# A change to a kernel

A Trainium2 kernel in raw Bass. Each change is traced through the code before it is run; then its result is given, and at the end why.

## The inputs

The reference program's inputs, by name, type and shape:

~~~text
x: float32 [100000, 128]
src: int32 [50000]
dst: int32 [50000]
edge_attr_10: float32 [50000, 10]
edge_weight: float32 [50000]
L0_gnn_W1_l: float32 [128, 128]
L0_gnn_b1_l: float32 [128]
L0_gnn_W1_r: float32 [128, 128]
L0_gnn_W2_l: float32 [128, 128]
L0_gnn_b2_l: float32 [128]
L0_gnn_W2_r: float32 [128, 128]
L1_gnn_Wl: float32 [4, 128, 128]
L1_gnn_Wr: float32 [4, 128, 128]
L1_gnn_b: float32 [4, 128]
L2_gnn_W0: float32 [128, 128]
L2_gnn_b0: float32 [128]
L2_gnn_W1: float32 [128, 128]
L2_gnn_b1: float32 [128]
L2_gnn_att: float32 [4, 32]
L2_gnn_scale: float32 [128]
L2_gnn_offset: float32 [128]
L3_gnn_Wq: float32 [128, 128]
L3_gnn_bq: float32 [128]
L3_gnn_Wk: float32 [128, 128]
L3_gnn_bk: float32 [128]
L3_gnn_Wv: float32 [128, 128]
L3_gnn_bv: float32 [128]
L3_gnn_We: float32 [128, 10]
L3_gnn_Wskip: float32 [128, 128]
L3_gnn_bskip: float32 [128]
L3_gnn_gamma: float32 [128]
L3_gnn_beta: float32 [128]
~~~

## The kernel

This version passes the check below. Parts that the changes do not touch are left out, as marked.

~~~python
from contextlib import ExitStack
import concourse.bass as bass
from concourse import mybir
F32 = mybir.dt.float32
I32 = mybir.dt.int32
U8 = mybir.dt.uint8
BF16 = mybir.dt.bfloat16
F16 = mybir.dt.float16
ALU = mybir.AluOpType
ACT = mybir.ActivationFunctionType
AX_X = mybir.AxisListType.X
P = 128
RPP = 4
GROUP = P * RPP
# ... lines 15 to 29 left out
    def at(self, r, n):
        before = len([x for x in self.rounds if x < r]) * self.per_round
        return (n + before) * self.step + (self.step == 1)
def gnn_kernel(nc, io, out):
# ... lines 34 to 41 left out
    TAILP = (N - UNITS * UNIT - GROUP) // RPP
    assert UNITS * UNIT + GROUP + TAILP * RPP == N and 0 < TAILP <= P
    BLOCKS = -(-E // BLOCK)
    BLOCKS += BLOCKS % 2
    PAIRS = BLOCKS // 2
# ... lines 47 to 54 left out
    SAGE, GAT, TR = "sage", "gat", "tr"
    dram = {n: nc.dram_tensor(n, [N, D], F32).ap() for n in ("node_a", "node_b", "node_x", "agg0", "agg1")}
    x_in, node_a, node_b, node_x = io["x"], dram["node_a"], dram["node_b"], dram["node_x"]
    agg = [dram["agg0"], dram["agg1"]]
    w1 = [io["L1_gnn_Wl"][k] for k in range(4)]
    v1 = [io["L1_gnn_Wr"][k] for k in range(4)]
    c1 = [io["L1_gnn_b"][k:k + 1, :] for k in range(4)]
    def row(v):
        return v.unsqueeze(0)
    ROUNDS = [
        (SAGE, "norm", x_in, None, node_a, io["L0_gnn_W1_l"], io["L0_gnn_W1_r"], row(io["L0_gnn_b1_l"])),
        (SAGE, "norm_ln", node_a, x_in, node_x, io["L0_gnn_W2_l"], io["L0_gnn_W2_r"], row(io["L0_gnn_b2_l"])),
        (SAGE, "relu", node_x, None, node_a, w1[0], v1[0], c1[0]),
        (SAGE, "relu", node_a, None, node_b, w1[1], v1[1], c1[1]),
        (SAGE, "relu", node_b, None, node_a, w1[2], v1[2], c1[2]),
        (SAGE, "relu_ln", node_a, node_x, node_b, w1[3], v1[3], c1[3]),
        (GAT, "gat", node_b, node_b, node_x, None, io["L2_gnn_W1"], row(io["L2_gnn_b1"])),
        (TR, "tr", node_x, None, node_a, None, io["L3_gnn_Wskip"], row(io["L3_gnn_bskip"])),
    ]
# ... lines 74 to 79 stand in the diff
    all_dense = list(range(NR))
    all_store = list(range(NR + 1))
    tails = {k: [r for r in range(NR) if ROUNDS[r][1] == k] for k in ("norm", "norm_ln", "relu", "relu_ln", "gat", "tr")}
    norm_rounds = tails["norm"] + tails["norm_ln"]
    t1_rounds = tails["norm_ln"] + tails["gat"]
    ln_rounds = sorted(tails["norm_ln"] + tails["relu_ln"] + tails["gat"] + [R_OUT])
    res_rounds = sorted(tails["norm_ln"] + tails["relu_ln"] + tails["gat"])
    with ExitStack() as ctx:
        def sb(name, shape, dt=F32):
            return ctx.enter_context(nc.sbuf_tensor(name, shape, dt))
        def sb2(name, shape, dt=F32):
            return [sb(f"{name}{k}", shape, dt) for k in range(2)]
        def sem(name):
            return ctx.enter_context(nc.semaphore(name))
        def edge_stage(name, rounds, step=1):
            return Stage([sem(f"{name}{k}") for k in range(2)], rounds, PAIRS, step)
# ... lines 96 to 101 left out
        ident = sb("ident", [P, P])
# ... lines 103 to 108 left out
        unit_end = [sb(f"unit_end{t}", [1, PAIRS + 1], I32) for t in range(2)]
# ... lines 110 to 186 left out
        h_in, agg_in, res_in = sb2("h_in", [P, RPP, P]), sb2("agg_in", [P, RPP, P]), sb2("res_in", [P, RPP, P])
        h_t = sb2("h_t", [P, RPP, P])
        total, t2 = sb2("total", [P, RPP, P]), sb2("t2", [P, RPP, P])
        t1, sq = ([zeros[:, (2 * n + k) * GROUP:(2 * n + k + 1) * GROUP].rearrange("p (j f) -> p j f", j=RPP)
                   for k in range(2)] for n in range(2))
        h_out = sb2("h_out", [P, RPP, P])
        small = sb2("small", [P, 6, RPP])
        small2 = sb2("small2", [P, 6, RPP])
        spark = sb("spark", [1, 2])
        st6, mv = sb2("st6", [P, RPP, 6]), sb2("mv", [P, RPP, 2])
        pe_bank = [ctx.enter_context(nc.psum_tensor(f"edge_bank{k}", [P, BLOCK], F32)) for k in range(4)]
        ht_bank = [ctx.enter_context(nc.psum_tensor(f"ht_bank{k}", [P, GROUP], F32)) for k in range(2)]
        o_bank = [ctx.enter_context(nc.psum_tensor(f"o_bank{k}", [P, GROUP], F32)) for k in range(2)]
# ... lines 200 to 218 left out
        gidx_ready = Stage([sem(f"gidx_ready{q}") for q in range(2)], all_edges, PAIRS + 1)
# ... lines 220 to 241 left out
        agg_loaded = unit_stage("agg_loaded", all_store, 16)
# ... lines 243 to 246 left out
        sum_ready = unit_stage("sum_ready", all_dense)
        sq_ready = unit_stage("sq_ready", norm_rounds)
        ss_ready = unit_stage("ss_ready", norm_rounds)
        nrm_ready = unit_stage("nrm_ready", norm_rounds)
        t1_ready = unit_stage("t1_ready", t1_rounds)
        t2_ready = unit_stage("t2_ready", ln_rounds)
        var_ready = unit_stage("var_ready", ln_rounds)
        sd_ready = unit_stage("sd_ready", ln_rounds)
        gvar_ready = unit_stage("gvar_ready", tails["gat"])
        gsd_ready = unit_stage("gsd_ready", tails["gat"])
        grs_ready = unit_stage("grs_ready", tails["gat"])
        gln_ready = unit_stage("gln_ready", tails["gat"])
        rs_ready = unit_stage("rs_ready", ln_rounds)
        out_ready = unit_stage("out_ready", all_store)
        stored = unit_stage("stored", all_store, 16)
        hot_ready = unit_stage("hot_ready", [R_TR])
        bn_ready = unit_stage("bn_ready", [R_TR])
# ... lines 264 to 266 left out
        class Steps:
            def __init__(self, dve, semaphore, base, count, iteration, per=None):
                per = count if per is None else per
# ... lines 270 to 279 left out
                assert self.n == self.count
        def unit_rows(t):
            return t[0:UNITS * UNIT].rearrange("(u h p j) f -> u h p (j f)", h=2, p=P, j=RPP)
        def group_dram(t, u, s):
            if isinstance(u, int):
                first = u * UNIT + s * GROUP
                p = width(u, s)
                return t[first:first + p * RPP].rearrange("(p j) f -> p (j f)", j=RPP)
            return unit_rows(t)[bass.ds(u, 1), s].rearrange("o p f -> (o p) f")
        def width(u, s):
            return TAILP if isinstance(u, int) and u == UNITS and s == 1 else P
        def flat(t, p=P):
            return t[0:p].rearrange("p j f -> p (j f)")
        def bc_rows(t, p):
            return t[0:p].unsqueeze(1).to_broadcast([p, RPP, P])
        def order(r):
# ... lines 296 to 301 stand in the diff
                lo = eng.value_load(end[0:1, bass.ds(i, 1)], min_val=0, max_val=UNITS - 3)
                hi = eng.value_load(end[0:1, bass.ds(i + 1, 1)], min_val=0, max_val=UNITS - 3)
                with eng.If(lo < hi):
                    with eng.Fori(lo, hi) as u:
                        unit(u)
            edge_pair(PAIRS - 1)
            before_units(PAIRS)
            lo = eng.value_load(end[0:1, PAIRS - 1:PAIRS], min_val=0, max_val=UNITS - 3)
            with eng.Fori(lo, UNITS - 2) as u:
                unit(u)
            for u in range(UNITS - 2, UNITS + 1):
                unit(u)
        def out_units(eng, out_unit):
            twos = (UNITS - 2) // 2
            with eng.Fori(0, twos) as n:
                out_unit(2 * n, 0)
# ... lines 318 to 324 left out
        while at_zero < N:
            big_zero.append((at_zero, min(P, (N - at_zero) // RPP), RPP))
            at_zero += big_zero[-1][1] * RPP
# ... lines 328 to 334 left out
        def _(sp):
# ... lines 336 to 346 left out
            for r in range(NR):
                _, _, _, _, _, wl, wr, b = ROUNDS[r]
                if wl is not None:
# ... lines 350 to 366 left out
            for t in range(2):
                if t == 1:
                    for n in range(2):
                        for q in range(2):
                            sp.wait_ge(rec_out[q], (n + 1) * PAIRS * CPB * 16)
# ... lines 372 to 386 left out
            for r in range(NR):
                kind, tail, h_of, res_of, _, _, _, _ = ROUNDS[r]
# ... lines 389 to 394 left out
                def edge_pair(i, r=r, kind=kind):
                    if kind == GAT:
                        load_weights(i, 1)
                        if not (isinstance(i, int) and i == PAIRS - 1):
                            load_weights(i + 1, 0)
                    if kind == TR and not (isinstance(i, int) and i == PAIRS - 1):
                        load_attr(i + 1)
# ... lines 402 to 414 left out
                def load_h(u, r=r, h_of=h_of):
                    for s in range(2):
                        sp.wait_ge(htp_ready[s], htp_ready.at(r, u))
                        sp.sem_inc(sp_turn, 1)
                        sp.dma_start(flat(h_in[s], width(u, s)), group_dram(h_of, u, s)).then_inc(h_loaded[s], 16)
                def unit(u, r=r, res_of=res_of):
                    for s in range(2):
                        sp.wait_ge(sum_ready[s], sum_ready.at(r, u))
                        sp.sem_inc(sp_turn, 1)
                        sp.dma_start(flat(agg_in[s], width(u, s)), group_dram(agg[order(r)], u, s)).then_inc(agg_loaded[s], 16)
                    if res_of is not None:
                        for s in range(2):
                            sp.wait_ge(t2_ready[s], t2_ready.at(r, u))
                            sp.sem_inc(sp_turn, 1)
                            sp.dma_start(flat(res_in[s], width(u, s)), group_dram(res_of, u, s)).then_inc(res_loaded[s], 16)
                    if not isinstance(u, int) or u + 2 <= UNITS:
                        load_h(u + 2)
                if kind == TR:
                    load_attr(0)
                if kind == GAT:
# ... lines 435 to 437 left out
                schedule(sp, r, edge_pair, before_units, unit)
# ... lines 439 to 442 left out
            def out_unit(u, turn):
                for s in range(2):
                    sp.wait_ge(t2_ready[s], t2_ready.at(r, u))
                    sp.sem_inc(sp_turn, 1)
                    sp.dma_start(flat(agg_in[s], width(u, s)), group_dram(node_x, u, s)).then_inc(agg_loaded[s], 16)
# ... lines 448 to 453 left out
        def _(pool):
            pool.memset(ident[:], 0.0).then_inc(prep_pool, 1)
# ... lines 456 to 460 left out
            pool.affine_select(out=ident[:], in_=ident[:], compare_op=ALU.not_equal, fill=1.0, base=0,
# ... lines 462 to 466 left out
            for n in range(2):
                with pool.Fori(0, PAIRS) as i:
                    for q in range(2):
                        pool.wait_ge(slot_ready[q], n * PAIRS + i + 2)
# ... lines 471 to 476 left out
            for r in range(NR):
                kind, _, h_of, _, _, _, _, _ = ROUNDS[r]
# ... lines 479 to 481 left out
                def gathers(q, r=r, kind=kind, h_of=h_of):
# ... lines 483 to 485 left out
                    if kind == TR:
# ... lines 487 to 493 left out
                def next_gathers(q, n, r=r):
                    pool.wait_ge(gt_ready[q], gt_ready.at(r, n - 1))
                    pool.wait_ge(gidx_ready[q], gidx_ready.at(r, n))
# ... lines 497 to 503 left out
                for q in range(2):
                    pool.wait_ge(gidx_ready[q], gidx_ready.at(r, 1))
                    gathers(q)
                if kind in STAGGERED:
                    for q in range(2):
                        next_gathers(q, 2)
                    with pool.Fori(0, PAIRS - 2) as i:
# ... lines 511 to 513 left out
                    for n in (PAIRS - 1, PAIRS):
# ... lines 515 to 517 left out
                with pool.Fori(0, PAIRS - 1) as i:
                    for step, q in ((gathers, 0), (gathers, 1), (scatters, 0), (scatters, 1)):
                        if step == gathers:
                            pool.wait_ge(gt_ready[q], gt_ready.at(r, i + 1))
                            pool.wait_ge(gidx_ready[q], gidx_ready.at(r, i + 2))
# ... lines 523 to 527 left out
                for q in range(2):
                    pool.wait_ge(sidx_ready[q], sidx_ready.at(r, PAIRS))
                    pool.wait_ge(y_ready[q], y_ready.at(r, PAIRS))
                    scatters(q)
        @block.tensor
        def _(pe):
            pe.wait_ge(prep_pool, 8)
            pe.wait_ge(loaded, 16 * len(LOADS))
            for name, bank, col in PREP_W:
                pe.transpose(bank[:, col:col + P], natural[name][:], ident[:]).then_inc(prep_pe, 1)
            pe.transpose(pe_bank[3][0:EDIM, 0:P], we_nat[:], ident[:]).then_inc(prep_pe, 1)
            pe.wait_ge(att_ready, 1)
            pe.matmul(o_bank[0][:, 0:P], natural["W0"][:], att_rep[:], start=True, stop=True)
            pe.matmul(o_bank[0][:, P:P + 1], att_rep[:], cols[:, C_B0:C_B0 + 1], start=True, stop=True,
                      skip_group_check=True).then_inc(prep_pe, 1)
            pe.wait_ge(prep_act, 9)
            def transposed(tables, semaphore):
                for t, bank in tables:
                    for k in range(CPB):
                        last = pe.transpose(bank[:, k * BLOCKS:(k + 1) * BLOCKS], t[:, k * P:(k + 1) * P],
                                            ident[0:BLOCKS, 0:BLOCKS])
                last.then_inc(semaphore, 1)
            pe.wait_ge(last_start, 1)
            pe.transpose(pe_bank[0][0:1, 0:BLOCKS], carry_col[:], ident[0:BLOCKS, 0:BLOCKS]).then_inc(last_start_t, 1)
            pe.wait_ge(first_start, 1)
            pe.transpose(pe_bank[1][0:BLOCKS, 0:1], carry_row[:, 0:BLOCKS], ident[0:1, 0:1]).then_inc(first_start_t, 1)
            for t in range(2):
                pe.wait_ge(tab_ready, t + 1)
                pe.transpose(pe_bank[1][0:1, 0:BLOCKS], key_f[:, 0:1], ident[0:BLOCKS, 0:BLOCKS])
                transposed([(otherc_f, ht_bank[0]), (keyc_f, ht_bank[1]), (scat_f, o_bank[1])]
# ... lines 558 to 560 left out
                for n in range(2):
                    pe.wait_ge(sort_ready, n + 1)
                    pe.wait_ge(tab_used, 1)
                    transposed([(rec_f[:, :, 0] if n else other_f, ht_bank[0]), (rec_f[:, :, 1] if n else key_f, ht_bank[1]),
                                (rec_f[:, :, 2] if n else wt_f, o_bank[1]), (digit_f, pe_bank[0])], sort_t)
# ... lines 566 to 569 left out
                    for m in range(2):
                        for first in range(0, width_n, P):
                            last = min(first + P, width_n)
                            pe.matmul(rank[m][:, first:last], no_ones[:], no_ones[:, 0:last - first], start=first == 0, stop=False,
                                      skip_group_check=True)
                    with pe.Fori(0, BLOCKS) as b:
                        for k in range(CPB):
                            pe.wait_ge(hot, (b + loop) * CPB + k + 1)
                            for m in range(2):
                                count = pe.matmul(rank[m][:, 0:width_n], all_ones[:], onehot[k][:, 0:width_n], start=False,
                                                  stop=False, skip_group_check=True)
                            count.then_inc(counted[k], 1)
                    loop += BLOCKS
                    def earlier(k):
                        pe.matmul(rank[k % 2][:, 0:width_n], before_ones[:], onehot[k][:, 0:width_n], start=False, stop=False,
                                  skip_group_check=True).then_inc(ranked, 1)
                    def the_rest(k, more):
                        pe.matmul(rank[k % 2][:, 0:width_n], rest_ones[:], onehot[k][:, 0:width_n], start=False, stop=False,
                                  skip_group_check=True).then_inc(counted[k], 1)
                        if more:
                            pe.matmul(rank[k % 2][:, 0:width_n], all_ones[:], onehot[(k + 1) % CPB][:, 0:width_n], start=False,
                                      stop=False, skip_group_check=True)
# ... lines 592 to 601 left out
                    pe.matmul(rank[1][:, 0:width_n], all_ones[:], onehot[0][:, 0:width_n], start=False, stop=False,
                              skip_group_check=True)
                    with pe.Fori(0, BLOCKS - 1) as b:
# ... lines 605 to 607 left out
            for r in range(NR):
                kind, tail = ROUNDS[r][0:2]
                def sage_pair(i, r=r):
                    for q in range(2):
                        pe.wait_ge(gathered[q], gathered.at(r, i + 1))
                        pe.wait_ge(run_ready[q], run_ready.at(r, i))
                        for k in range(CPB):
                            last = pe.transpose(pe_bank[q][:, k * P:(k + 1) * P], gath[q][:, k, :], ident[:])
                        last.then_inc(gt_ready[q], 1)
                    for q in range(2):
                        pe.wait_ge(run_ready[q], run_ready.at(r, i + 1))
                        pe.wait_ge(y_ready[q], y_ready.at(r, i))
                        for k in range(CPB):
                            last = pe.matmul(pe_bank[2 + q][:, k * P:(k + 1) * P], run[q][:, k * P:(k + 1) * P],
                                             w_l[r][:], start=True, stop=True, skip_group_check=True)
                        last.then_inc(yp_ready[q], 1)
                def rows_out(i, q, r):
                    pe.wait_ge(sums_ready[q], sums_ready.at(r, i + 1))
                    for k in range(CPB):
                        pe.transpose(pe_bank[q][:, k * P:(k + 1) * P], num[q][:, k * P:(k + 1) * P], ident[:])
                    for k in range(CPB):
                        last = pe.matmul(pe_bank[2 + q][:, k * HEADS:(k + 1) * HEADS], den[q][:, k * P:(k + 1) * P],
                                         head_pick[:], start=True, stop=True, skip_group_check=True)
                    last.then_inc(yp_ready[q], 1)
                def gat_front(i, q, r=r):
                    pe.wait_ge(gathered[q], gathered.at(r, i + 1))
                    pe.wait_ge(y_ready[q], y_ready.at(r, i))
                    for k in range(CPB):
                        last = pe.transpose(pe_bank[q][:, k * P:(k + 1) * P], gath[q][:, k, :], ident[:])
# ... lines 637 to 640 left out
                def tr_front(i, q, r=r):
# ... lines 642 to 644 left out
                    for k in range(CPB):
                        pe.transpose(pe_bank[q][:, k * P:(k + 1) * P], gath[q][:, k, :], ident[:])
                    for k in range(CPB):
                        last = pe.transpose(pe_bank[2 + q][:, k * P:(k + 1) * P], gath_d[q][:, k, :], ident[:])
# ... lines 649 to 651 left out
                    for k in range(CPB):
                        last = pe.transpose(pe_bank[q][0:EDIM, k * P:(k + 1) * P], attr[q][:, k, :], ident[:])
# ... lines 654 to 658 left out
                def gat_pair(i, r=r):
                    for q in range(2):
                        rows_out(i, q, r)
                        if not (isinstance(i, int) and i == PAIRS - 1):
                            gat_front(i + 1, q)
                def tr_score(i, q, r=r):
                    pe.wait_ge(prod_ready[q], prod_ready.at(r, i + 1))
                    pe.matmul(pe_bank[q][:], score_ones[:], prod[q][:], start=True, stop=True).then_inc(score_ready[q], 1)
                def tr_values(i, q, r=r):
                    pe.matmul(pe_bank[2 + q][:], wv_t[:], gsrc_t[q][:], start=True, stop=False)
                    pe.matmul(pe_bank[2 + q][:], we_t[:], attr_t[q][:], start=False, stop=True).then_inc(val_ready[q], 1)
                def tr_pair(i, r=r):
                    more = not (isinstance(i, int) and i == PAIRS - 1)
                    tr_front(i, 1)
                    rows_out(i, 0, r)
                    tr_score(i, 1)
                    tr_values(i, 1)
                    if more:
                        tr_front(i + 1, 0)
                    rows_out(i, 1, r)
# ... lines 679 to 685 stand in the diff
                        pe.wait_ge(ht_ready[s], ht_ready.at(r, u))
                        if tail == "tr" and not (isinstance(u, int) and u == 0):
                            pe.wait_ge(bn_ready[s], bn_ready.at(r, u - 1))
                        for j in range(RPP):
                            last = pe.transpose(ht_bank[s][:, j * P:j * P + p], h_in[s][0:p, j, :], ident[0:p, 0:p])
                        last.then_inc(htp_ready[s], 1)
# ... lines 692 to 705 stand in the diff
                        for s in range(2):
                            p = width(u, s)
                            pe.wait_ge(out_ready[s], out_ready.at(r, u + 1))
                            if not isinstance(u, int) or u + 1 <= UNITS:
                                pe.wait_ge(ht_ready[s], ht_ready.at(r, u + 2))
                            for j in range(RPP):
                                last = pe.transpose(ht_bank[s][:, j * P:j * P + p], h_out[s][0:p, j, :], ident[0:p, 0:p])
                            last.then_inc(hot_ready[s], 1)
                if kind == GAT:
                    for q in range(2):
                        gat_front(0, q)
                if kind == TR:
                    tr_front(0, 0)
                    tr_score(0, 0)
                    tr_values(0, 0)
                front(0)
                schedule(pe, r, {SAGE: sage_pair, GAT: gat_pair, TR: tr_pair}[kind], lambda i: None, unit)
            r = R_OUT
            def out_front(u):
                for s in range(2):
                    p = width(u, s)
                    pe.wait_ge(h_loaded[s], h_loaded.at(r, u + 1))
                    pe.wait_ge(ht_ready[s], ht_ready.at(r, u))
                    for j in range(RPP):
                        last = pe.transpose(ht_bank[s][:, j * P:j * P + p], h_in[s][0:p, j, :], ident[0:p, 0:p])
                    last.then_inc(htp_ready[s], 1)
                for s in range(2):
                    p = width(u, s)
                    pe.wait_ge(ht_ready[s], ht_ready.at(r, u + 1))
                    pe.wait_ge(t2_ready[s], t2_ready.at(r, u))
                    for j in range(RPP):
                        last = pe.transpose(o_bank[s][0:p, j * P:(j + 1) * P], h_t[s][:, j, 0:p], ident[:])
# ... lines 738 to 742 left out
        def _(act):
# ... lines 744 to 753 left out
            act.activation(w_att[:], o_bank[0][:, 0:P], ACT.Copy).then_inc(prep_act, 1)
            act.activation(cols[:, C_BATT:C_BATT + 1], o_bank[0][:, P:P + 1], ACT.Copy).then_inc(prep_act, 1)
            act.wait_ge(tables_done, 1)
            for r in range(NR):
                kind, tail, _, _, h_to, _, _, _ = ROUNDS[r]
                act.wait_ge(keep_in, 16 * len([x for x in keep_loads if x <= r]))
                def sage_pair(i, r=r):
# ... lines 761 to 799 left out
                def gat_pair(i, r=r):
                    more = not (isinstance(i, int) and i == PAIRS - 1)
# ... lines 802 to 808 left out
                def tr_pair(i, r=r):
                    more = not (isinstance(i, int) and i == PAIRS - 1)
                    tr_gathered(i, 1)
                    exponentials(i, 0, r)
                    tr_keys(i, 1)
                    if more:
                        tr_gathered(i + 1, 0)
                    exponentials(i, 1, r)
                    if more:
                        tr_keys(i + 1, 0)
                def store(u, s, r, h_to):
                    act.wait_ge(out_ready[s], out_ready.at(r, u + 1))
                    act.dma_start(group_dram(h_to, u, s), flat(h_out[s], width(u, s))).then_inc(stored[s], 16)
                def front(u, r=r):
                    for s in range(2):
                        p = width(u, s)
                        act.wait_ge(htp_ready[s], htp_ready.at(r, u + 1))
# ... lines 826 to 831 stand in the diff
                        front(u + 1)
                    if tail in ("norm", "norm_ln"):
# ... lines 834 to 842 stand in the diff
                            act.wait_ge(sum_ready[s], sum_ready.at(r, u + 1))
# ... lines 844 to 855 stand in the diff
                        for s in range(2):
                            p = width(u, s)
                            act.wait_ge(ss_ready[s], ss_ready.at(r, u + 1))
                            act.activation(small[s][0:p, 1, :], small[s][0:p, 0, :], ACT.Sqrt).then_inc(nrm_ready[s], 1)
                    if tail == "gat":
                        for s in range(2):
                            p = width(u, s)
                            act.wait_ge(gvar_ready[s], gvar_ready.at(r, u + 1))
                            act.activation(small[s][0:p, 1, :], small[s][0:p, 0, :], ACT.Sqrt).then_inc(gsd_ready[s], 1)
                        for s in range(2):
                            p = width(u, s)
                            act.wait_ge(grs_ready[s], grs_ready.at(r, u + 1))
                            act.wait_ge(out_ready[s], out_ready.at(r, u))
                            for j in range(RPP):
                                last = act.activation(t2[s][0:p, j, :], t1[s][0:p, j, :], ACT.Identity,
                                                      scale=small[s][0:p, 2, j:j + 1], bias=small2[s][0:p, 0, j:j + 1])
                            last.then_inc(gln_ready[s], 1)
                    if tail in ("norm_ln", "relu_ln", "gat"):
# ... lines 874 to 879 left out
                def roots(u, s, r):
                    p = width(u, s)
                    act.wait_ge(var_ready[s], var_ready.at(r, u + 1))
                    act.activation(small[s][0:p, 4, :], small[s][0:p, 3, :], ACT.Sqrt).then_inc(sd_ready[s], 1)
                def normalised(u, s, r, of=t2, turn=0):
                    p = width(u, s)
                    act.wait_ge(rs_ready[s], rs_ready.at(r, u + 1))
                    act.wait_ge(stored[s], stored.at(r, u))
                    for j in range(RPP):
                        last = act.activation(h_out[s][0:p, j, :], of[s][0:p, j, :], ACT.Identity,
                                              scale=small2[s][0:p, 2 + 2 * turn, j:j + 1],
                                              bias=small2[s][0:p, 3 + 2 * turn, j:j + 1])
                    last.then_inc(out_ready[s], 1)
# ... lines 893 to 898 left out
                if kind == TR:
                    fetch(ACT.Exp, 2 * PAIRS + 1)
                    tr_front(0, 0)
                if kind == GAT:
# ... lines 903 to 905 left out
                front(0)
                schedule(act, r, {SAGE: sage_pair, GAT: gat_pair, TR: tr_pair}[kind], lambda i: None, unit)
# ... lines 908 to 911 left out
            def out_front(u):
                for s in range(2):
                    p = width(u, s)
                    act.wait_ge(htp_ready[s], htp_ready.at(r, u + 1))
                    act.wait_ge(mm_ready[s], mm_ready.at(r, u))
                    act.activation(h_t[s][:, :, 0:p], ht_bank[s][:].rearrange("p (j n) -> p j n", j=RPP)[:, :, 0:p],
                                   ACT.Identity, scale=bn_work[:, 4:5], bias=bn_work[:, 5:6]).then_inc(ht_ready[s], 1)
            def out_unit(u, turn):
# ... lines 920 to 923 left out
                for s in range(2):
                    normalised(u, s, r, (t2, total)[turn], turn)
# ... lines 926 to 932 left out
        def _(dve):
# ... lines 934 to 965 left out
            for part in range(3):
                done(dve.tensor_copy(b_low[:], b_rep[:]))
                done(dve.tensor_copy(b_wide[:], b_low[:]))
                if part == 0:
                    done(dve.tensor_scalar(b_parts[:], b_wide[:], ident[0:3, 0:1], None, ALU.mult))
                else:
                    done(dve.scalar_tensor_tensor(b_parts[:], b_wide[:], ident[0:3, part:part + 1], b_parts[:], ALU.mult, ALU.add))
# ... lines 973 to 979 left out
            def build_tables(t):
# ... lines 981 to 1012 left out
                dve.tensor_copy(idx[t][:, 0:BLOCKS, 2 * CPB:3 * CPB], by_block(o_bank[1]))
                if t == 0:
                    dve.tensor_copy(inv[:], by_block(pe_bank[0]))
                end = unit_end[t][0:1, 1:PAIRS + 1]
# ... lines 1017 to 1023 left out
            for n_pass in range(2):
# ... lines 1025 to 1033 left out
                for c, bank in enumerate((ht_bank[0], ht_bank[1], o_bank[1])):
# ... lines 1035 to 1039 left out
                with dve.Fori(0, BLOCKS) as b:
# ... lines 1041 to 1049 left out
                def place_pair(i, final):
                    for q in range(2):
                        b = 2 * i + q
                        for k in range(CPB):
                            dve.wait_ge(hot, (b + loop) * CPB + k + 1)
                            dve.wait_ge(placed, (b + n_pass * BLOCKS) * CPB + k + 1)
                            if k == 0:
                                dve.wait_ge(slot_ready[1 - q], i + q + n_pass * PAIRS + 1)
# ... lines 1058 to 1065 left out
                        dve.wait_ge(rec_out[q], (i + n_pass * PAIRS) * CPB * 16)
# ... lines 1067 to 1071 left out
                with dve.Fori(0, PAIRS - 1) as i:
                    place_pair(i, False)
                place_pair(PAIRS - 1, True)
# ... lines 1075 to 1077 left out
            done(dve.tensor_copy(wt_f[:], rec_f[:, :, 2]))
            build_tables(1)
            dve.wait_ge(prep_act, 9)
            for stage in Stage.every:
                for s in range(2):
                    if stage.step == 1:
                        dve.sem_inc(stage[s], 1)
            dve.sem_inc(fetched, 1)
            dve.sem_inc(edge_steps, 1)
            dve.sem_inc(unit_steps, 1)
            dve.sem_inc(tables_done, 1)
            esteps, usteps = 1, 1
            for r in range(NR):
                kind, tail = ROUNDS[r][0:2]
                eper = {SAGE: 0, GAT: 2 * 8, TR: 2 * 6}[kind]
                uper = {"norm": 2 * 2, "norm_ln": 2 * 5, "relu": 0, "relu_ln": 2 * 3, "gat": 2 * 8, "tr": 0}[tail]
                dve.wait_ge(keep_in, 16 * len([x for x in keep_loads if x <= r]))
                for q in range(2):
                    dve.wait_ge(gathered[q], gathered.at(r, 0))
                    dve.tensor_copy(g_idx[q][:], idx[order(r)][:, q, 0:2 * CPB]).then_inc(gidx_ready[q], 1)
                def next_gather(i, q, r):
                    dve.wait_ge(gathered[q], gathered.at(r, i + 1))
                    if ROUNDS[r][0] == TR:
                        dve.wait_ge(gathered_d[q], gathered_d.at(r, i + 1))
                    dve.tensor_copy(g_idx[q][:], idx[order(r)][:, bass.ds(2 * i + 2 + q, 1), 0:2 * CPB].rearrange("p o k -> p (o k)")
                                    ).then_inc(gidx_ready[q], 1)
                def next_scatter(i, q, r):
                    dve.wait_ge(scattered[q], scattered.at(r, i))
                    dve.tensor_copy(s_idx[q][:], idx[order(r)][:, bass.ds(2 * i + q, 1), 2 * CPB:3 * CPB].rearrange("p o k -> p (o k)")
                                    ).then_inc(sidx_ready[q], 1)
                def keep_of(i, q):
                    return keep[:, bass.ds((2 * i + q) * BLOCK, BLOCK)]
                def sage_pair(i, r=r):
                    for q in range(2):
                        next_gather(i, q, r)
                        dve.wait_ge(gt_ready[q], gt_ready.at(r, i + 1))
                        dve.wait_ge(yp_ready[q], yp_ready.at(r, i))
                        dve.wait_ge(run_ready[1 - q], run_ready.at(r, i + q))
# ... lines 1116 to 1129 left out
                def sums(i, q, r, st, values, bias_col, weighted_by):
                    before = 1 - q
                    dve.wait_ge(exp_ready[q], exp_ready.at(r, i + 1))
                    if weighted_by is not None:
# ... lines 1134 to 1162 left out
                def rows_done(i, q, st, r=r):
                    divided_rows(i, q, r, st)
                    next_scatter(i, q, r)
                    if not (isinstance(i, int) and i == PAIRS - 1):
# ... lines 1167 to 1174 left out
                def gat_pair(i, r=r, base=esteps + 6, per=eper):
                    more = not (isinstance(i, int) and i == PAIRS - 1)
# ... lines 1177 to 1200 left out
                def tr_pair(i, r=r, base=esteps, per=eper):
# ... lines 1202 to 1208 left out
                    if not (isinstance(i, int) and i == PAIRS - 1):
# ... lines 1210 to 1212 left out
                def statistics(st, s, p, of):
                    for j in range(RPP):
                        last = dve.bn_stats(st6[s][0:p, j, :], of[0:p, j, :])
                    st.done(last)
                    dve.sem_inc(dve_turn, 1)
                    for j in range(RPP):
                        last = dve.bn_aggr(mv[s][0:p, j, :], st6[s][0:p, j, :])
                    st.done(last)
                def layer_norm(st, u, r, of=t2, turn=0):
                    for s in range(2):
                        p = width(u, s)
                        statistics(st, s, p, of[s])
                        dve.tensor_scalar(small[s][0:p, 3, :], mv[s][0:p, :, 1], LN_EPS, None, ALU.add).then_inc(var_ready[s], 1)
                    for s in range(2):
                        p = width(u, s)
                        scale = small2[s][0:p, 2 + 2 * turn, :]
                        dve.wait_ge(sd_ready[s], sd_ready.at(r, u + 1))
                        st.done(dve.reciprocal(scale, small[s][0:p, 4, :]))
                        dve.scalar_tensor_tensor(small2[s][0:p, 3 + 2 * turn, :], mv[s][0:p, :, 0], -1.0, scale,
# ... lines 1232 to 1243 stand in the diff
                            p = width(u, s)
                            dve.wait_ge(sq_ready[s], sq_ready.at(r, u + 1))
                            dve.tensor_reduce(small[s][0:p, 0, :], sq[s][0:p], AX_X, ALU.add).then_inc(ss_ready[s], 1)
                        for s in range(2):
                            p = width(u, s)
                            dve.wait_ge(nrm_ready[s], nrm_ready.at(r, u + 1))
                            st.done(dve.tensor_scalar(small[s][0:p, 2, :], small[s][0:p, 1, :], 1e-12, None, ALU.max))
                            st.done(dve.reciprocal(small[s][0:p, 5, :], small[s][0:p, 2, :]))
                            if tail == "norm":
                                dve.wait_ge(stored[s], stored.at(r, u))
                                for j in range(RPP):
                                    last = dve.tensor_scalar(h_out[s][0:p, j, :], total[s][0:p, j, :], small[s][0:p, 5, j:j + 1],
                                                             0.0, ALU.mult, ALU.max)
                                last.then_inc(out_ready[s], 1)
                            else:
                                dve.wait_ge(t1_ready[s], t1_ready.at(r, u + 1))
                                dve.wait_ge(res_loaded[s], res_loaded.at(r, u + 1))
                                dve.wait_ge(out_ready[s], out_ready.at(r, u))
                                for j in range(RPP):
                                    last = dve.scalar_tensor_tensor(t2[s][0:p, j, :], t1[s][0:p, j, :], small[s][0:p, 5, j:j + 1],
                                                                    res_in[s][0:p, j, :], ALU.mult, ALU.add)
                                last.then_inc(t2_ready[s], 1)
                    if tail == "relu_ln":
                        for s in range(2):
                            p = width(u, s)
# ... lines 1269 to 1275 stand in the diff
                            p = width(u, s)
                            dve.wait_ge(t1_ready[s], t1_ready.at(r, u + 1))
                            statistics(st, s, p, t1[s])
                            dve.tensor_scalar(small[s][0:p, 0, :], mv[s][0:p, :, 1], 1e-9, None, ALU.add).then_inc(gvar_ready[s], 1)
                        for s in range(2):
                            p = width(u, s)
                            dve.wait_ge(gsd_ready[s], gsd_ready.at(r, u + 1))
                            st.done(dve.reciprocal(small[s][0:p, 2, :], small[s][0:p, 1, :]))
                            dve.scalar_tensor_tensor(small2[s][0:p, 0, :], mv[s][0:p, :, 0], -1.0, small[s][0:p, 2, :],
                                                     ALU.mult, ALU.mult).then_inc(grs_ready[s], 1)
                        for s in range(2):
                            p = width(u, s)
                            dve.wait_ge(res_loaded[s], res_loaded.at(r, u + 1))
                            st.mark(dve.tensor_tensor(res_in[s][0:p], res_in[s][0:p], bc_rows(offset_bc, p), ALU.add))
                        for s in range(2):
                            p = width(u, s)
                            dve.wait_ge(gln_ready[s], gln_ready.at(r, u + 1))
                            st.done(dve.tensor_tensor(t2[s][0:p], t2[s][0:p], bc_rows(scale_bc, p), ALU.mult))
                            dve.tensor_tensor(t2[s][0:p], t2[s][0:p], res_in[s][0:p], ALU.add).then_inc(t2_ready[s], 1)
                    if tail in ("norm_ln", "relu_ln", "gat"):
                        for s in range(2):
                            dve.wait_ge(t2_ready[s], t2_ready.at(r, u + 1))
                        layer_norm(st, u, r)
                    if tail == "tr":
                        for s in range(2):
                            p = width(u, s)
                            g = 2 * u + s
                            dve.wait_ge(hot_ready[s], hot_ready.at(r, u + 1))
                            place = bn_stat[:, g, :] if isinstance(u, int) else bn_stat[:, bass.ds(g, 1), :].rearrange("p o c -> p (o c)")
                            dve.bn_stats(place, ht_bank[s][:].rearrange("p (j n) -> p j n", j=RPP)[:, :, 0:p]).then_inc(bn_ready[s], 1)
                    st.end()
                if kind == GAT:
# ... lines 1308 to 1314 stand in the diff
                dve.wait_ge(bn_ready[s], bn_ready.at(R_TR, UNITS + 1))
            done(dve.bn_aggr(bn_work[:, 0:2], bn_stat[:].rearrange("p g c -> p (g c)")))
            done(dve.tensor_scalar(bn_work[:, 2:3], bn_work[:, 1:2], 1e-5, None, ALU.add))
            dve.sem_inc(bn_var, 1)
            dve.wait_ge(prep_act, 10)
            done(dve.reciprocal(bn_work[:, 6:7], bn_work[:, 3:4]))
            done(dve.tensor_tensor(bn_work[:, 4:5], cols[:, C_GAMMA:C_GAMMA + 1], bn_work[:, 6:7], ALU.mult))
            done(dve.tensor_tensor(bn_work[:, 7:8], bn_work[:, 0:1], bn_work[:, 4:5], ALU.mult))
            done(dve.tensor_tensor(bn_work[:, 5:6], cols[:, C_BETA:C_BETA + 1], bn_work[:, 7:8], ALU.subtract))
            dve.sem_inc(bn_coef, 1)
            r = R_OUT
            oper = 2 * 3
            def out_unit(u, turn):
                st = Steps(dve, unit_steps, usteps, oper, u)
                of = (t2, total)[turn]
                for s in range(2):
                    p = width(u, s)
                    dve.wait_ge(mm_ready[s], mm_ready.at(r, u + 1))
                    dve.wait_ge(agg_loaded[s], agg_loaded.at(r, u + 1))
                    dve.wait_ge(out_ready[s], out_ready.at(r, u - 1))
                    dve.tensor_tensor(flat(of[s], p), o_bank[s][0:p, :], flat(agg_in[s], p), ALU.add).then_inc(t2_ready[s], 1)
                for s in range(2):
                    dve.wait_ge(t2_ready[s], t2_ready.at(r, u + 1))
# ... lines 1338 to 1344 left out
def kernel(**inputs):
# ... lines 1346 to 1350 left out
    for name in _INS:
        a = _np.ascontiguousarray(inputs[name])
        arrays[f"in_{name}_dram"] = a
        io[name] = nc.dram_tensor(f"in_{name}_dram", a.shape, mybir.dt.from_np(a.dtype), kind="ExternalInput").ap()
    out = nc.dram_tensor("out_0_dram", inputs["x"].shape, F32, kind="ExternalOutput").ap()
# ... lines 1356 to 1358 left out
~~~

## The check

Each version is built for the chip and then run in the instruction-level simulator with its race detector on. The run must end, and the outputs must be finite and agree with the reference within bounds. A version can fail by a data race, a semaphore race, a deadlock, NaN or inf, wrong values, a read of memory that it has not written, or a refusal by the build. The simulator fills memory that was never written with NaN and refuses most reads of bytes that still belong to an earlier tile. The race detector takes semaphore waits and drains, with what follows from them, as order. Queue order serves between TensorE's matmuls and transposes, except in the row-tile case below; on another engine it does not order a compute instruction's write after an earlier compute instruction's read, whatever the distance. It also counts as data races, when nothing orders them, two engines on one PSUM bank and 32-partition quadrant, reads included; two matmuls from different row tiles of one tiling mode into one bank and quadrant; and two Pool instructions in which different Q7 cores both read or both write the same 16 partitions, the cores being counted from each operand's start partition. A wait on an engine's compute instruction covers its earlier compute instructions. Most reads of SBUF or PSUM bytes last written under another tensor's name are refused, padding included.

## Change 1, to the kernel above

~~~diff
--- before.py
+++ after.py
@@ -74,6 +74,7 @@
     NR = len(ROUNDS)
     STAGGERED = (GAT, TR,)
     R_GAT, R_TR, R_OUT = 6, 7, 8
+    SUM_ON_PE = ("norm_ln", "relu", "relu_ln", "gat", "tr")
     sage_rounds = [r for r in range(NR) if ROUNDS[r][0] == SAGE]
     soft_rounds = [R_GAT, R_TR]
     all_edges = list(range(NR))
@@ -296,6 +297,11 @@
             return 1 if ROUNDS[r][0] == GAT else 0
         def schedule(eng, r, edge_pair, before_units, unit):
             end = unit_end[order(r)]
+            if unit is None:
+                with eng.Fori(0, PAIRS - 1) as i:
+                    edge_pair(i)
+                edge_pair(PAIRS - 1)
+                return
             with eng.Fori(0, PAIRS - 1) as i:
                 edge_pair(i)
                 before_units(i)
@@ -679,7 +685,9 @@
                     if more:
                         tr_score(i + 1, 0)
                         tr_values(i + 1, 0)
-                def front(u, r=r, tail=tail):
+                bank_read = {"norm": sum_ready, "norm_ln": t1_ready, "relu": out_ready, "relu_ln": t2_ready, "gat": t1_ready,
+                             "tr": out_ready}[tail]
+                def front(u, r=r, tail=tail, bank_read=bank_read):
                     for s in range(2):
                         p = width(u, s)
                         pe.wait_ge(h_loaded[s], h_loaded.at(r, u + 1))
@@ -692,14 +700,22 @@
                     for s in range(2):
                         p = width(u, s)
                         pe.wait_ge(ht_ready[s], ht_ready.at(r, u + 1))
-                        pe.wait_ge(sum_ready[s], sum_ready.at(r, u))
+                        pe.wait_ge(bank_read[s], bank_read.at(r, u))
                         pe.matmul(o_bank[s][0:p, :], ones_parts[:, 0:p], b_parts[:, r, :].unsqueeze(1).to_broadcast([3, RPP, P]),
                                   start=True, stop=False, skip_group_check=True)
                         for j in range(RPP):
                             last = pe.matmul(o_bank[s][0:p, j * P:(j + 1) * P], h_t[s][:, j, 0:p], w_r[r][:],
-                                             start=False, stop=j == RPP - 1, skip_group_check=True)
+                                             start=False, stop=j == RPP - 1 and tail not in SUM_ON_PE, skip_group_check=True)
                         last.then_inc(mm_ready[s], 1)
+                def add_aggregate(u, r=r):
+                    for s in range(2):
+                        p = width(u, s)
+                        pe.wait_ge(agg_loaded[s], agg_loaded.at(r, u + 1))
+                        pe.matmul(o_bank[s][0:p, :], ident[0:p, 0:p], flat(agg_in[s], p), start=False, stop=True,
+                                  skip_group_check=True).then_inc(sum_ready[s], 1)
                 def unit(u, r=r, tail=tail):
+                    if tail in SUM_ON_PE:
+                        add_aggregate(u)
                     if not isinstance(u, int) or u + 1 <= UNITS:
                         front(u + 1)
                     if tail == "tr":
@@ -826,6 +842,10 @@
                         act.wait_ge(mm_ready[s], mm_ready.at(r, u))
                         act.activation(h_t[s][:, :, 0:p], ht_bank[s][:].rearrange("p (j n) -> p j n", j=RPP)[:, :, 0:p],
                                        ACT.Copy).then_inc(ht_ready[s], 1)
+                def summed(s, p, tail=tail):
+                    if tail in SUM_ON_PE:
+                        return o_bank[s][0:p, :].rearrange("p (j f) -> p j f", j=RPP)
+                    return total[s][0:p]
                 def unit(u, r=r, tail=tail, h_to=h_to):
                     ahead = not isinstance(u, int) or u + 1 <= UNITS
                     if ahead and tail != "gat":
@@ -834,9 +854,9 @@
                         for s in range(2):
                             p = width(u, s)
                             act.wait_ge(sum_ready[s], sum_ready.at(r, u + 1))
-                            act.activation(sq[s][0:p], total[s][0:p], ACT.Square).then_inc(sq_ready[s], 1)
+                            act.activation(sq[s][0:p], summed(s, p), ACT.Square).then_inc(sq_ready[s], 1)
                             if tail == "norm_ln":
-                                act.activation(t1[s][0:p], total[s][0:p], ACT.Relu).then_inc(t1_ready[s], 1)
+                                act.activation(t1[s][0:p], summed(s, p), ACT.Relu).then_inc(t1_ready[s], 1)
                     if tail in ("relu", "tr"):
                         for s in range(2):
                             p = width(u, s)
@@ -844,12 +864,12 @@
                             act.wait_ge(stored[s], stored.at(r, u))
                             if tail == "tr":
                                 act.wait_ge(hot_ready[s], hot_ready.at(r, u))
-                            act.activation(h_out[s][0:p], total[s][0:p], ACT.Relu).then_inc(out_ready[s], 1)
+                            act.activation(h_out[s][0:p], summed(s, p), ACT.Relu).then_inc(out_ready[s], 1)
                     if tail == "gat":
                         for s in range(2):
                             p = width(u, s)
                             act.wait_ge(sum_ready[s], sum_ready.at(r, u + 1))
-                            act.activation(t1[s][0:p], total[s][0:p], ACT.Relu).then_inc(t1_ready[s], 1)
+                            act.activation(t1[s][0:p], summed(s, p), ACT.Relu).then_inc(t1_ready[s], 1)
                     if ahead and tail == "gat":
                         front(u + 1)
                     if tail in ("norm", "norm_ln"):
@@ -1232,12 +1252,11 @@
                                                  ALU.mult, ALU.mult).then_inc(rs_ready[s], 1)
                 def unit(u, r=r, tail=tail, base=usteps, per=uper):
                     st = Steps(dve, unit_steps, base, per, u)
-                    for s in range(2):
+                    for s in range(2 if tail == "norm" else 0):
                         p = width(u, s)
                         dve.wait_ge(mm_ready[s], mm_ready.at(r, u + 1))
                         dve.wait_ge(agg_loaded[s], agg_loaded.at(r, u + 1))
-                        if r not in ln_rounds:
-                            dve.wait_ge(out_ready[s], out_ready.at(r, u))
+                        dve.wait_ge(out_ready[s], out_ready.at(r, u))
                         dve.tensor_tensor(flat(total[s], p), o_bank[s][0:p, :], flat(agg_in[s], p), ALU.add).then_inc(sum_ready[s], 1)
                     if tail in ("norm", "norm_ln"):
                         for s in range(2):
@@ -1269,7 +1288,7 @@
                             dve.wait_ge(res_loaded[s], res_loaded.at(r, u + 1))
                             dve.wait_ge(sum_ready[s], sum_ready.at(r, u + 1))
                             dve.wait_ge(out_ready[s], out_ready.at(r, u))
-                            dve.scalar_tensor_tensor(flat(t2[s], p), flat(total[s], p), 0.0, flat(res_in[s], p), ALU.max,
+                            dve.scalar_tensor_tensor(flat(t2[s], p), o_bank[s][0:p, :], 0.0, flat(res_in[s], p), ALU.max,
                                                      ALU.add).then_inc(t2_ready[s], 1)
                     if tail == "gat":
                         for s in range(2):
@@ -1308,7 +1327,7 @@
                     gat_first()
                 if kind == TR:
                     tr_first()
-                schedule(dve, r, {SAGE: sage_pair, GAT: gat_pair, TR: tr_pair}[kind], lambda i: None, unit)
+                schedule(dve, r, {SAGE: sage_pair, GAT: gat_pair, TR: tr_pair}[kind], lambda i: None, None if tail == "relu" else unit)
                 esteps += eper * PAIRS
                 usteps += uper * (UNITS + 1)
             for s in range(2):
~~~

### Trace

1. The hunks, in order.
 - `SUM_ON_PE` names every tail but "norm".
 - `schedule` with `unit is None` runs edge pairs only.
 - PE `front` waits on `bank_read` instead of `sum_ready` before it writes `o_bank[s]`.
 - The `w_r` matmuls leave the group open; `add_aggregate` adds `agg_in[s]` through `ident` and increments `sum_ready[s]`.
 - ACT `summed` picks `o_bank[s]` or `total[s]` for `sq`, `t1` and `h_out`.
 - DVE keeps its sum only for "norm".
 - relu_ln reads `o_bank[s]` for `t2`.
 - DVE gets `None` for relu rounds.

2. Legality of the new matmul. Stationary is `ident[0:p, 0:p]`, moving is `flat(agg_in[s], p)` = [p, 512] fp32, output `o_bank[s][0:p, :]` = 2048 bytes, one bank. `ident` is written by Pool and PE waits `prep_pool, 8`. For the last tail unit p = TAILP and only partitions 0..p-1 of `agg_in` enter, the same rows the DMA loads. No unwritten row meets a zero of `ident`.

3. Does the add accumulate rather than overwrite? The bias matmul with `start=True` covers [0:p] and 512 columns; the four `w_r` matmuls and the add use `start=False` over the same partitions. The Trainium skill (PSUM) says a matmul without `first_mm` adds where the bit is set. Sage, GAT and TR pairs between `front(u)` and `add_aggregate(u)` write `pe_bank`, and transposes write `ht_bank`, so no other printed start touches `o_bank[s]`. Every operand starts at partition 0, so there is no row tile at a different start. The sum is bias + root term + aggregate.

4. Who frees the bank inside a round? norm_ln: ACT reads for `sq`, then for `t1`; `t1_ready` sits on the second read. relu and tr: the only reader increments `out_ready`. relu_ln: the DVE read increments `t2_ready`. gat: the ACT read increments `t1_ready`. With `at` for step 1, `front(0)` waits the count before the round plus the initial 1; `front(1)` one more, after the read of unit 0; `front(UNITS)` waits for the read of UNITS-1. All readers are covered.

5. At a round boundary the readers change. Round 1 `front(0)` waits `t1_ready.at(1, 0)` = 0 + 1, already met at the start, while DVE may still be reading `o_bank` in round 0's last unit. Is that a collision? The same loop first has `pe.wait_ge(ht_ready[s], ht_ready.at(r, u + 1))`. ACT increments that in its round-1 `front(0)`, after its round-0 last unit waited `sum_ready` at UNITS+1, which DVE raised on completing the read. That closes 0 to 1.
 - 4 to 5: the reader is ACT itself, and the wait on ACT's later instruction covers it.
 - 5 to 6: `t1_ready.at(6, 0)` counts only round 1, but ACT's `roots` waits `var_ready`, after DVE's `t2`. The call lies in lines left out, yet the `sd_ready` and `out_ready` that others wait for need it.
 - 7 to the output round: `ht_ready` again.

6. `agg_in` reuse: SP waits `sum_ready.at(r, u)` before the load; PE raises it on the matmul that reads `agg_in`. In the output round SP waits only `t2_ready` in the printed part. Lines 439 to 442 are left out; the round's node_a input comes from stores made after `out_ready`, itself after `sum_ready`. Nothing printed shows a gap.

7. `sum_ready` now has two producers. Can a wait be met by either? PE's first increment in round 1 follows `agg_loaded.at(1, 1)`, whose DMA SP issued after `sum_ready.at(1, 0)`, that is, all DVE increments of round 0. The producers are ordered, so no ambiguous wait appears.

8. The removed DVE sum also gave ACT order over buffers, because `sum_ready` used to follow all of DVE's earlier work. Is `t1` still safe in norm_ln? DVE reads `t1` for `t2`; later `var_ready` then `rs_ready` rise, and ACT waits both in unit u before writing `t1` in unit u+1. `sq` is closed by ACT's wait on `ss_ready`. In gat ACT reads `t1` itself, then overwrites it next unit, and queue order does not serve. The chain is `gln_ready` to DVE, then `rs_ready` back to ACT through `normalised`: closed.

9. DVE's own write after read: `mv` is read for `rs_ready`, then rewritten by `bn_aggr` next unit. In gat the DVE wait on `t1_ready` covers it, since ACT raises that after waiting the previous `rs_ready`. In norm_ln and relu_ln DVE waits `out_ready.at(r, u)` before `t2`, and that follows `rs_ready`. `small[5]` is covered by DVE's own wait on `t2_ready`. `res_in` reloads after `t2_ready`. `t2` still waits for `out_ready`.

10. Does PE now block where it did not? At unit u it waits `agg_loaded` for u. Before, `front(u+1)` waited `sum_ready.at(r, u + 1)`, which needed the same load, so edge progress is held no more than before. In relu_ln the matmul of `front(u+1)` also needs `t2` of u, thus `res_loaded` of u, which SP issues ahead of `load_h(u + 2)`. ACT's `front(u+1)` needs PE's transposes, which come before that wait. In tr, `add_aggregate(u)`, transposes, ACT `h_out`, matmuls, hot transposes, then DVE `bn_stats` form a line. At the last unit `front` is skipped. No cycle.

11. DVE skipping units in relu: `uper` is 0, so `usteps` stays right. Pairs run 0..PAIRS-2, then PAIRS-1, the same set as before. Units between pairs may be none even in the old schedule (`If(lo < hi)`), so pair-to-pair order within the loop cannot rest on them. Across rounds `next_gather(0)` waits for a gather of the new round, and other engines get `sum_ready` from PE. No relu buffer needs DVE.

12. Operands: ACT may read PSUM at [p, 4, 128]; DVE has one PSUM input, `o_bank`, beside `res_in` in SBUF. Both are legal. `summed` and `bank_read` are bound per round.

13. Weighing: the riskiest access is PE's `front(0)` write to `o_bank` in round 1, with a stale `t1_ready` wait; the preceding `ht_ready.at(r, u + 1)` wait closes it. The remaining doubt lies in left-out waits and lost DVE order. The forecast is a pass.

Verdict before the run: it passes the check (chance of passing: 82 in 100).

### Result

The version failed with a data race.

~~~text
RaceCondition: Single-core race (core 0)
WRITE(g_idx1) without proper synchronization with prior op WRITE(g_idx1) which is DVE instruction #9618, but this WRITE is only synchronized with DVE instructions through #9616.
Prior Instruction I-10642 : DVE TensorCopy wait:S[gathered1]>=9408 out=[dt.int32@g_idx1_set:[[8, 128], [1, 8]]] in=[dt.int32@idx0_set+1188:[[1200, 128], [1, 8]]]  update:S[gidx_ready1]++1
Current Instruction I-10653 : DVE TensorCopy wait:S[gathered1]>=9408 out=[dt.int32@g_idx1_set:[[8, 128], [1, 8]]] in=[dt.int32@idx0_set+12:[[1200, 128], [1, 8]]]  update:S[gidx_ready1]++1
~~~

## Trying a fix

Both instructions are DVE copies into `g_idx1`. The prior one reads `idx0` at 1188 = 99 * 12, so it fits `next_gather(PAIRS - 1, 1, r)` with `PAIRS` likely 49. The current one reads at 12, block 1: the copy that opens the next round. `gathered.at(r, PAIRS)` equals `gathered.at(r + 1, 0)`, hence 9408 twice. That count covers gathers issued before the prior copy; no gather uses that copy, so nothing orders #9618, and order reaches only #9616. Passing `None` for relu rounds removed the DVE units whose waits likely ordered the seam. The repair must make DVE wait for its own last copy. `gidx_ready[q]` counts exactly these copies, one opening plus `PAIRS` per round, so `gidx_ready.at(r, 0)` covers all earlier ones. Placed at the opening copy, it serves both q and every round.

~~~diff
--- before.py
+++ after.py
@@ -1115,4 +1115,5 @@
                 for q in range(2):
                     dve.wait_ge(gathered[q], gathered.at(r, 0))
+                    dve.wait_ge(gidx_ready[q], gidx_ready.at(r, 0))
                     dve.tensor_copy(g_idx[q][:], idx[order(r)][:, q, 0:2 * CPB]).then_inc(gidx_ready[q], 1)
                 def next_gather(i, q, r):
~~~

The new wait asks for 1 plus `PAIRS + 1` increments for each earlier round. DVE has already issued all of them, the first by the initial `sem_inc`, so it cannot deadlock, and the next increment comes after the wait. Copies inside a round stay ordered through `gathered`. The risk is a second DVE buffer in left-out lines that also leaned on the relu units, though round 2 ran its pairs without them. A pass is likely. Chance of passing: 83 in 100.

The patched version failed with a data race.

~~~text
PsumBankConflict: PSUM bank conflict (core 0): PE WRITE(ht_bank0) and the earlier DVE READ(ht_bank0) both use PSUM bank 4, partitions 0-31, and nothing orders them: the earlier instruction is DVE instruction #20995 and engine PE is only synchronized with DVE instructions through #20994. Two engines may not access one 2048-byte PSUM bank within the same 32-partition quadrant at the same time, reads included and whether or not their bytes overlap (here partitions 0-127 on DVE and 0-127 on PE): the bank is one single-ported RAM per partition and the hardware does not arbitrate. On trn2 the NEFF runs to completion and NRT reports TRAINIUM_NC_ERROR_TYPE_PSUM_COLLISION (NRT_EXEC_COMPLETED_WITH_ERR, code 1004), a colliding read can return corrupted data and a colliding Activation or DVE write is mostly dropped; measured for every pairing of a PE write, an Activation read or write and a DVE read or write in one block, clean across quadrants and across banks. Order the two with a semaphore wait, or put them on different banks. (neuron-cc's scheduler fences such pairs, in a pass concourse does
~~~

### A second try, on top of the first

The first fault is gone; another that it hid now shows. The message, cut at its end, sets PE's write of `ht_bank0` against DVE #20995. In this late phase the printed DVE reader is `bn_stats` of round 7. PE `front(u)` waits only `bn_ready.at(r, u - 1)`, and the hot transposes of unit u get `bn_ready.at(r, u)` from `front(u + 1)`. At u = `UNITS` that front is skipped, so `bn_stats` of unit `UNITS - 1` is uncovered; order through #20994 fits the last `bn_stats` of `UNITS - 2`. Before the change `out_ready` followed the `sum_ready` of DVE's unit `UNITS`, issued after that read; `add_aggregate` now raises `sum_ready` on PE. The repair must put PE behind the previous unit's `bn_stats`. A wait at the hot transposes does so for both s.

~~~diff
--- before.py
+++ after.py
@@ -723,4 +723,5 @@
                             p = width(u, s)
                             pe.wait_ge(out_ready[s], out_ready.at(r, u + 1))
+                            pe.wait_ge(bn_ready[s], bn_ready.at(r, u))
                             if not isinstance(u, int) or u + 1 <= UNITS:
                                 pe.wait_ge(ht_ready[s], ht_ready.at(r, u + 2))
~~~

`bn_ready.at(r, u)` counts `bn_stats` of units 0 to u - 1 plus the initial 1. Unit 0 passes at once, middle units repeat the wait of `front(u + 1)`, and the last unit gains the missing order. The awaited `bn_stats` needs only hot transposes PE has already issued, so no cycle forms. What remains is the output round, where left-out waits likely cover the last `bn_stats`; the change did not alter that read's order. Chance of passing: 88 in 100.

The patched version passed the check.

The run of the first try shows the `g_idx1` race gone; the last confirms both waits in the simulator, the patched version not having been run on a chip. Each wait supplies a completion order that was missing, so the patch cures both faults and keeps the whole change. In middle units the second wait only repeats what `front(u + 1)` already waited for. That left-out waits cover the last `bn_stats` stayed a guess, though the run reports nothing there.

## Why change 1 failed

In a relu round of the passing kernel, three DVE units at least followed the last pair. Each sum raised `sum_ready`, ACT raised `out_ready`, and DVE waited for it in the next unit, which covered the earlier copy. The deciding rule is the one the first message applies: queue order does not synchronise two DVE writes, so a wait or a drain has to.

The second fault falls under another rule of the check: two engines on one PSUM bank and 32-partition quadrant need an order between them, reads included. The message names no unit; that the pair is the hot transposes of unit `UNITS` and the `bn_stats` of unit `UNITS - 1` is read from the printed waits, and the last patch, which adds only a wait for that read, bears it out by passing.

On a chip harm from the first fault is unlikely: the Trainium skill's PSUM page calls VectorE's queue strict FIFO, and the `g_idx[0]` copy stands between the writes. The second is graver there: by the same page, a PE write that meets a DVE read of one bank and quadrant is a collision, which the hardware does not arbitrate.

The trace in hindsight. Step 11 went wrong. Its "`next_gather(0)` waits for a gather of the new round" is true, but it does not bear out "No relu buffer needs DVE": the step never visited the start-of-round copy, whose `gathered.at(r, 0)` equals the count of the last pair before it. Step 9 tested DVE's own hazards for unit buffers only, not `g_idx`.

Step 10 asks only whether an engine blocks, and its "No cycle" holds; but neither it nor step 8, which looked at ACT's lost order alone, asked what orders PE's write after DVE's read in tr's last unit. The race at the round boundary stopped the run before this second fault could show; the first try's run then reported it. The forecast of a pass in step 13 was therefore wrong, though what it says of PE's `front(0)` write to `o_bank` holds.

To carry over. When an engine's step is removed or its semaphore moves to another producer, list every later access that relied on the round trip through it, above all at round boundaries and in the peeled last unit, including buffers the step never touches.
